# A change to a kernel

A Trainium2 kernel in Tile for eight cores. Each change is traced through the code before it is run; then its result is given, and at the end why.

## The reference

~~~python
import numpy as np
import jax
import jax.numpy as jnp
def _softmax(x, axis=-1):
    return jax.nn.softmax(x, axis=axis)
def _gelu(x):
    return jax.nn.gelu(x, approximate=True)
def _silu(x):
    return jax.nn.silu(x)
def _sigmoid(x):
    return jax.nn.sigmoid(x)
def _layernorm(x, axis=-1, eps=1e-05):
    m = jnp.mean(x, axis=axis, keepdims=True)
    v = jnp.var(x, axis=axis, keepdims=True)
    return (x - m) / jnp.sqrt(v + eps)
def _scatter_add(tgt, idx, src, axis=0):
    return tgt.at[idx].add(src)
def _segment_sum(src, seg, n):
    return jax.ops.segment_sum(src, seg, n)
kernel_name = 'mk_macaron_d1_jaxref_r4_9f8d67'
def setup_float32(seed: int=0):
    np.random.seed(seed)
    _w = jnp.asarray
    def _L0_attn_setup():
        import math
        import jax, jax.numpy as jnp
        import numpy as np
        N_HEAD = 16
        def _rope_cos_sin(l, head_dim):
            scale = jnp.arange(0, head_dim, 2, dtype=jnp.float32)[:head_dim // 2]
            freqs = 1.0 / 10000.0 ** scale
            angles = jnp.arange(l, dtype=jnp.float32)[:, None] * freqs[None, :]
            return (jnp.cos(angles), jnp.sin(angles))
        def _rope_apply(x, cos, sin):
            b, l, h, hd = x.shape
            xp = x.astype(jnp.float32).reshape(b, l, h, hd // 2, 2)
            xr, xi = (xp[..., 0], xp[..., 1])
            c = cos[None, :, None, :]
            s = sin[None, :, None, :]
            out_r = xr * c - xi * s
            out_i = xr * s + xi * c
            out = jnp.stack([out_r, out_i], axis=-1).reshape(b, l, h, hd)
            return out.astype(x.dtype)
        key = jax.random.key(0)
        ks = jax.random.split(key, 9)
        b, l, d = (2, 512, 256)
        sc = 1.0 / math.sqrt(d)
        inp = {'x': jax.random.normal(ks[0], (b, l, d), dtype=jnp.float32), 'Wq': jax.random.normal(ks[1], (d, d), dtype=jnp.float32) * sc, 'bq': jnp.zeros((d,), dtype=jnp.float32), 'Wk': jax.random.normal(ks[2], (d, d), dtype=jnp.float32) * sc, 'bk': jnp.zeros((d,), dtype=jnp.float32), 'Wv': jax.random.normal(ks[3], (d, d), dtype=jnp.float32) * sc, 'bv': jnp.zeros((d,), dtype=jnp.float32), 'Wo': jax.random.normal(ks[4], (d, d), dtype=jnp.float32) * sc, 'bo': jnp.zeros((d,), dtype=jnp.float32)}
        return inp
    _L0_attn_in = _L0_attn_setup()
    def _L0_ffn_setup():
        import jax, jax.numpy as jnp
        import numpy as np
        B, S, H, E, I, K = (2, 512, 256, 8, 256, 2)
        ALPHA, LIMIT = (1.702, 7.0)
        key = jax.random.key(0)
        ks = jax.random.split(key, 5)
        sc = 0.02
        return {'hidden_states': jax.random.normal(ks[0], (B, S, H), jnp.float32), 'router_weight': jax.random.normal(ks[1], (H, E), jnp.float32) * sc, 'gate_up_proj': jax.random.normal(ks[2], (E, H, 2 * I), jnp.float32) * sc, 'gate_up_proj_bias': jnp.zeros((E, 2 * I), jnp.float32), 'down_proj': jax.random.normal(ks[3], (E, I, H), jnp.float32) * sc, 'down_proj_bias': jnp.zeros((E, H), jnp.float32)}
    _L0_ffn_in = _L0_ffn_setup()
    _d = {'L0_attn_x': _L0_attn_in['x'], 'L0_attn_Wq': _L0_attn_in['Wq'], 'L0_attn_bq': _L0_attn_in['bq'], 'L0_attn_Wk': _L0_attn_in['Wk'], 'L0_attn_bk': _L0_attn_in['bk'], 'L0_attn_Wv': _L0_attn_in['Wv'], 'L0_attn_bv': _L0_attn_in['bv'], 'L0_attn_Wo': _L0_attn_in['Wo'], 'L0_attn_bo': _L0_attn_in['bo'], 'L0_ffn_router_weight': _L0_ffn_in['router_weight'], 'L0_ffn_gate_up_proj': _L0_ffn_in['gate_up_proj'], 'L0_ffn_gate_up_proj_bias': _L0_ffn_in['gate_up_proj_bias'], 'L0_ffn_down_proj': _L0_ffn_in['down_proj'], 'L0_ffn_down_proj_bias': _L0_ffn_in['down_proj_bias']}
    _x0 = _d['L0_attn_x']
    _d['L0_attn_x'] = jax.random.normal(jax.random.fold_in(jax.random.key(0), 1), (1, 4096, 256), dtype=_x0.dtype)
    del _x0
    return _d
def reference_float32(L0_attn_x, L0_attn_Wq, L0_attn_bq, L0_attn_Wk, L0_attn_bk, L0_attn_Wv, L0_attn_bv, L0_attn_Wo, L0_attn_bo, L0_ffn_router_weight, L0_ffn_gate_up_proj, L0_ffn_gate_up_proj_bias, L0_ffn_down_proj, L0_ffn_down_proj_bias):
    def _L0_attn_ref(x, Wq, bq, Wk, bk, Wv, bv, Wo, bo):
        import math
        import jax, jax.numpy as jnp
        import numpy as np
        N_HEAD = 16
        def _rope_cos_sin(l, head_dim):
            scale = jnp.arange(0, head_dim, 2, dtype=jnp.float32)[:head_dim // 2]
            freqs = 1.0 / 10000.0 ** scale
            angles = jnp.arange(l, dtype=jnp.float32)[:, None] * freqs[None, :]
            return (jnp.cos(angles), jnp.sin(angles))
        def _rope_apply(x, cos, sin):
            b, l, h, hd = x.shape
            xp = x.astype(jnp.float32).reshape(b, l, h, hd // 2, 2)
            xr, xi = (xp[..., 0], xp[..., 1])
            c = cos[None, :, None, :]
            s = sin[None, :, None, :]
            out_r = xr * c - xi * s
            out_i = xr * s + xi * c
            out = jnp.stack([out_r, out_i], axis=-1).reshape(b, l, h, hd)
            return out.astype(x.dtype)
        b, l, d = x.shape
        h = N_HEAD
        hd = d // h
        q = (x @ Wq + bq).reshape(b, l, h, hd)
        k = (x @ Wk + bk).reshape(b, l, h, hd)
        v = (x @ Wv + bv).reshape(b, l, h, hd)
        cos, sin = _rope_cos_sin(l, hd)
        q = _rope_apply(q, cos, sin)
        k = _rope_apply(k, cos, sin)
        score = jnp.einsum('blhd,bmhd->bhlm', q, k) / math.sqrt(hd)
        ctx = jnp.einsum('bhlm,bmhd->blhd', score, v).reshape(b, l, d)
        return ctx @ Wo + bo
    def _L0_ffn_ref(hidden_states, router_weight, gate_up_proj, gate_up_proj_bias, down_proj, down_proj_bias):
        import jax, jax.numpy as jnp
        import numpy as np
        B, S, H, E, I, K = (2, 512, 256, 8, 256, 2)
        ALPHA, LIMIT = (1.702, 7.0)
        Bt, St, Ht = hidden_states.shape
        x = hidden_states.reshape(-1, Ht)
        T = x.shape[0]
        logits = x @ router_weight
        top_vals, top_idx = jax.lax.top_k(logits, K)
        scores = jax.nn.softmax(top_vals, axis=-1)
        w = jnp.zeros((T, E), x.dtype).at[jnp.arange(T)[:, None], top_idx].set(scores)
        gu = jnp.einsum('th,ehf->tef', x, gate_up_proj) + gate_up_proj_bias
        gate = gu[..., ::2]
        up = gu[..., 1::2]
        gate = jnp.minimum(gate, LIMIT)
        up = jnp.clip(up, -LIMIT, LIMIT)
        glu = gate * jax.nn.sigmoid(gate * ALPHA)
        act = (up + 1.0) * glu
        down = jnp.einsum('tei,eih->teh', act, down_proj) + down_proj_bias
        out = jnp.einsum('te,teh->th', w, down)
        return out.reshape(Bt, St, Ht)
    x = L0_attn_x
    x = x + 0.5 * _L0_ffn_ref(_layernorm(x, axis=-1), L0_ffn_router_weight, L0_ffn_gate_up_proj, L0_ffn_gate_up_proj_bias, L0_ffn_down_proj, L0_ffn_down_proj_bias)
    x = x + _L0_attn_ref(_layernorm(x, axis=-1), L0_attn_Wq, L0_attn_bq, L0_attn_Wk, L0_attn_bk, L0_attn_Wv, L0_attn_bv, L0_attn_Wo, L0_attn_bo)
    x = x + 0.5 * _L0_ffn_ref(_layernorm(x, axis=-1), L0_ffn_router_weight, L0_ffn_gate_up_proj, L0_ffn_gate_up_proj_bias, L0_ffn_down_proj, L0_ffn_down_proj_bias)
    return x
_drawn_inputs = setup_float32
def setup_float32(seed=0):
    import zlib
    import numpy as np
    out = dict(_drawn_inputs(seed))
    spreads = {'L0_attn_bq': (0.0, 0.1),
     'L0_attn_bk': (0.0, 0.1),
     'L0_attn_bv': (0.0, 0.1),
     'L0_attn_bo': (0.0, 0.8),
     'L0_ffn_gate_up_proj_bias': (0.0, 0.685),
     'L0_ffn_down_proj_bias': (0.0, 0.1)}
    factors = {}
    for name, (base, spread) in spreads.items():
        noise = np.random.default_rng([zlib.crc32(name.encode()), seed]).standard_normal(out[name].shape)
        drawn = base * np.exp(spread * noise) if base else spread * noise
        out[name] = jnp.asarray(drawn.astype(out[name].dtype))
    for name, factor in factors.items():
        out[name] = (out[name] * factor).astype(out[name].dtype)
    return out
def setup_inputs():
    return {k: jnp.asarray(v).astype(jnp.bfloat16) for k, v in setup_float32(0).items()}
def reference(**inputs):
    out = reference_float32(**{k: v.astype(jnp.float32) for k, v in inputs.items()})
    return jax.tree.map(lambda v: v.astype(jnp.bfloat16), out)
~~~

## The kernel

This version passes the check below.

~~~python
from contextlib import ExitStack
import numpy as np
import concourse.bass as bass
import concourse.tile as tile
from concourse import dve_ops, mybir
F32 = mybir.dt.float32
BF16 = mybir.dt.bfloat16
U16 = mybir.dt.uint16
I32 = mybir.dt.int32
AF = mybir.ActivationFunctionType
OP = mybir.AluOpType
AX = mybir.AxisListType
NE = 8
H = 256
FF = 512
ALPHA = 1.702
EPS = 1e-5
G1 = [[0, 1], [2, 3]]
G2 = [[0, 1], [2], [3]]
ALL = [list(range(8))]
def input_shard_spec():
    return {"L0_attn_x": (None, ("core_a", "core_b", "hbm"), None)}
def _rope_table():
    freqs = np.array([1.0, 1e-8], np.float32)
    ang = (np.arange(4096, dtype=np.float32)[:, None] * freqs[None, :]).astype(np.float32)
    c, s = np.cos(ang), np.sin(ang)
    tab = np.stack([c[:, 0], c[:, 0], c[:, 1], c[:, 1], -s[:, 0], s[:, 0], -s[:, 1], s[:, 1]], axis=1)
    return np.ascontiguousarray(tab.astype(np.float32).reshape(8, 128, 32))
def _consts():
    import ml_dtypes
    c = np.zeros((128, 128 + 128 + 128 + 1024), np.float32)
    c[:, :128] = np.eye(128)
    for p in range(128):
        g = p // 16
        c[p, 128 + g * 16 : 128 + (g + 1) * 16] = 1.0
    c[:, 256:384] = 1.0
    for e in range(8):
        c[e, 384 + e * 128 : 384 + (e + 1) * 128] = 1.0
    return c.astype(ml_dtypes.bfloat16)
def kernel(tc, ins, outs):
    nc = tc.nc
    x_d = ins["L0_attn_x"]
    out_d = outs[0]
    gu_d = ins["L0_ffn_gate_up_proj"]
    dn_d = ins["L0_ffn_down_proj"]
    gub_d = ins["L0_ffn_gate_up_proj_bias"]
    dnb_d = ins["L0_ffn_down_proj_bias"]
    rt_d = ins["L0_ffn_router_weight"]
    rope_d = nc.inline_tensor(_rope_table(), name="ropetab")
    const_d = nc.inline_tensor(_consts(), name="consttab")
    pid = nc.gpsimd.partition_id()
    ET = mybir.EngineType
    PSUM = bass.MemoryType.PSUM
    with ExitStack() as st:
        cp = st.enter_context(tc.tile_pool(name="const", bufs=1))
        wp = st.enter_context(tc.tile_pool(name="work", bufs=2))
        ap_ = st.enter_context(tc.tile_pool(name="act", bufs=6))
        sp = st.enter_context(tc.tile_pool(name="small", bufs=4))
        ps_gu = st.enter_context(tc.tile_pool(name="psgu", bufs=4, space=PSUM))
        ps_acc = st.enter_context(tc.tile_pool(name="psacc", bufs=2, space=PSUM))
        ps_m = st.enter_context(tc.tile_pool(name="psm", bufs=2, space=PSUM))
        st.enter_context(tc.manual_schedule(engines={ET.PE, ET.Activation, ET.DVE}))
        dz = cp.tile([128, 256], BF16, name="dz")
        nc.vector.memset(dz[:], 0.0)
        def warm(n):
            wz = ps_gu.tile([128, 256], F32, name="wz", tag="gu")
            for _ in range(n):
                nc.tensor.matmul(wz[:], lhsT=dz[:, 0:128], rhs=dz[:], start=True, stop=True)
        nhalf = cp.tile([128, 4], F32, name="nhalf")
        nc.vector.memset(nhalf[:], -0.5)
        c7i = cp.tile([128, 1], F32, name="c7i")
        nc.vector.memset(c7i[:], 7.0)
        c7 = cp.tile([128, 1], F32, name="c7")
        xin = cp.tile([128, 4, H], BF16, name="xin")
        xsrc = x_d[0].rearrange("(p i) d -> p i d", i=4)
        nc.sync.dma_start(out=xin[:, 0:1], in_=xsrc[:, 0:1])
        nc.sync.dma_start(out=xin[:, 1:2], in_=xsrc[:, 1:2])
        cst = cp.tile([128, 1408], BF16, name="cst")
        nc.scalar.dma_start(out=cst[:, 0:128], in_=const_d[:, 0:128])
        rows = cp.tile([16, 256], BF16, name="rows")
        nc.scalar.dma_start(out=rows[:], in_=gub_d[:, :].rearrange("e (c f) -> (e c) f", c=2))
        nc.scalar.activation(c7[:], c7i[:], AF.Silu, scale=ALPHA)
        wgu = cp.tile([128, NE, 2, FF], BF16, name="wgu")
        wdn = cp.tile([128, NE, 2, H], BF16, name="wdn")
        def load_gu(e):
            nc.sync.dma_start(out=wgu[:, e], in_=gu_d[e].rearrange("(k p) f -> p k f", p=128))
        def load_dn(e):
            nc.sync.dma_start(out=wdn[:, e], in_=dn_d[e].rearrange("(k p) f -> p k f", p=128))
        load_gu(0)
        rt = cp.tile([128, 2, NE], BF16, name="rt")
        nc.gpsimd.dma_start(out=rt[:], in_=rt_d[:, :].rearrange("(k p) e -> p k e", p=128))
        nc.sync.dma_start(out=xin[:, 2:4], in_=xsrc[:, 2:4])
        nc.gpsimd.dma_start(out=cst[0:8, 256:], in_=const_d[0:8, 256:])
        dnb = cp.tile([8, H], BF16, name="dnb")
        nc.gpsimd.dma_start(out=dnb[:], in_=dnb_d[:, :])
        load_gu(1)
        load_dn(0)
        for e in range(2, NE):
            load_gu(e)
            load_dn(e - 1)
        load_dn(NE - 1)
        wqkv = cp.tile([128, 2, 3, H], BF16, name="wqkv")
        for j, nme in enumerate(("Wk", "Wv", "Wq")):
            nc.sync.dma_start(out=wqkv[:, :, j, :], in_=ins["L0_attn_" + nme][:, :].rearrange("(k p) f -> p k f", p=128))
        wo = cp.tile([128, 2, H], BF16, name="wo")
        nc.sync.dma_start(out=wo[:], in_=ins["L0_attn_Wo"][:, :].rearrange("(k p) f -> p k f", p=128))
        warm(18)
        ident = cst[:, 0:128]
        mask = cst[:, 128:256]
        ones = cst[0:1, 256:384]
        iota = cp.tile([128, 2, 2, NE], F32, name="iota")
        gb = cp.tile([128, 16], F32, name="gb")
        ub = cp.tile([128, NE, 2], F32, name="ub")
        iota_i = cp.tile([128, 2, 2, NE], I32, name="iota_i")
        nc.gpsimd.iota(iota_i[:], pattern=[[0, 4], [1, NE]], base=0, channel_multiplier=0)
        nc.gpsimd.tensor_copy(iota[:], iota_i[:])
        def bias_cols():
            tb = ps_m.tile([128, 2, 16], BF16, name="tb", tag="m")
            for s in range(2):
                nc.tensor.transpose(tb[:, s, :], rows[0:16, s::2], ident[0:16, 0:16])
            nc.scalar.activation(gb[:], tb[:, 0, :], AF.Copy, scale=ALPHA)
            nc.scalar.activation(ub[:].rearrange("p e c -> p (e c)"), tb[:, 1, :], AF.Copy, bias=1.0)
        def drain(*jobs):
            for job in jobs:
                for _ in job:
                    pass
        def ln_job(srcs, nm, res, crit=False, pre=None):
            nt = len(srcs)
            mvs, rss = [], []
            for a in range(nt):
                if pre:
                    pre(a)
                stats = sp.tile([128, 6], F32, name="stats")
                mv = sp.tile([128, 2], F32, name="mv")
                rs = sp.tile([128, 1], F32, name="rs")
                nc.vector.bn_stats(stats[:], srcs[a])
                nc.vector.bn_aggr(mv[:], stats[:])
                nc.vector.tensor_scalar(rs[:], mv[:, 1:2], EPS, None, OP.add)
                nc.gpsimd.tensor_tensor(rs[:], rs[:], nhalf[:, 0:1], OP.pow)
                mvs.append(mv)
                rss.append(rs)
                yield
            yield
            xn = wp.tile([128, nt, H], BF16, name="xn_" + nm)
            if not crit:
                tp = ps_m.tile([128, nt, 2, 128], BF16, name="tp", tag="m")
            xt = wp.tile([128, nt, 2, 128], BF16, name="xt_" + nm)
            if crit:
                for a in range(nt):
                    nc.vector.tensor_scalar(xn[:, a, :], srcs[a], mvs[a][:, 0:1], rss[a][:], OP.subtract, OP.mult)
                for a in range(nt):
                    tp = ps_m.tile([128, 2, 128], BF16, name="tp1", tag="m")
                    for c in range(2):
                        nc.tensor.transpose(tp[:, c, :], xn[:, a, c * 128 : (c + 1) * 128], ident)
                    if a == 0:
                        nc.scalar.activation(xt[:, a], tp[:], AF.Copy)
                    else:
                        nc.vector.tensor_copy(xt[:, a], tp[:])
                warm(2)
            else:
                for a in range(nt):
                    nc.vector.tensor_scalar(xn[:, a, :], srcs[a], mvs[a][:, 0:1], rss[a][:], OP.subtract, OP.mult)
                yield
                for a in range(nt):
                    for c in range(2):
                        nc.tensor.transpose(tp[:, a, c, :], xn[:, a, c * 128 : (c + 1) * 128], ident)
                yield
                for a in range(nt):
                    nc.scalar.activation(xt[:, a], tp[:, a], AF.Copy)
            res["xt"] = xt
            yield
        def router_job(res, nt):
            xt = res["xt"]
            lg_p = ps_m.tile([128, nt, NE], F32, name="lg_p", tag="m")
            for a in range(nt):
                for k in range(2):
                    nc.tensor.matmul(lg_p[:, a, :], lhsT=xt[:, a, k, :], rhs=rt[:, k, :], start=(k == 0), stop=(k == 1))
            yield
            lg = sp.tile([128, nt, NE], F32, name="lg")
            nc.vector.tensor_copy(lg[:], lg_p[:])
            v8 = sp.tile([128, nt, 8], F32, name="v8")
            i8 = sp.tile([128, nt, 8], U16, name="i8")
            for a in range(nt):
                nc.vector.max(v8[:, a, :], lg[:, a, :])
            vs = sp.tile([128, nt], F32, name="vs")
            nc.vector.tensor_tensor(vs[:], v8[:, :, 0], v8[:, :, 1], OP.add)
            for a in range(nt):
                nc.vector.max_index(i8[:, a, :], v8[:, a, :], lg[:, a, :])
            df = sp.tile([128, nt, NE], F32, name="df")
            nc.vector.scalar_tensor_tensor(df[:], vs[:].unsqueeze(2).to_broadcast([128, nt, NE]), -0.5, lg[:], OP.mult, OP.add)
            th = sp.tile([128, nt, NE], F32, name="th")
            nc.scalar.activation(th[:], df[:], AF.Tanh)
            m2 = sp.tile([128, nt, 2, NE], F32, name="m2")
            nc.vector.tensor_tensor(m2[:], iota[:, :nt], i8[:, :, 0:2].unsqueeze(3).to_broadcast([128, nt, 2, NE]), OP.is_equal)
            m1 = sp.tile([128, nt, NE], F32, name="m1")
            nc.vector.tensor_tensor(m1[:], m2[:, :, 0, :], m2[:, :, 1, :], OP.add)
            yield
            w = sp.tile([128, nt, NE], BF16, name="w")
            nc.vector.scalar_tensor_tensor(w[:], th[:], 1.0, m1[:], OP.add, OP.mult)
            yield
            wt_p = ps_m.tile([8, nt * 128], BF16, name="wt_p", tag="m")
            for a in range(nt):
                nc.tensor.transpose(wt_p[:, a * 128 : (a + 1) * 128], w[:, a, :], ident)
            wt = wp.tile([8, nt * 128], BF16, name="wt")
            nc.scalar.activation(wt[:], wt_p[:], AF.Copy, scale=0.25)
            res["wt"] = wt
            yield
        def ffn(groups, res, preps, post, extra=(), residual=None):
            jobs = list(extra)
            on_pool = {1: (0, 1, 2, 3, 4, 5), 2: (0, 2, 3, 5)}
            on_act = {1: (), 2: (1, 3, 5)}
            done = {}
            wbs, accs, acts, mulq, downq = {}, {}, {}, [], []
            def step():
                for job in list(jobs):
                    try:
                        next(job)
                    except StopIteration:
                        jobs.remove(job)
            def spread(j, e, per):
                if (j, e) in wbs:
                    return
                N = len(groups[j]) * 128
                wb_p = ps_m.tile([128, per, N], F32, name="wb_p", tag="m")
                for z in range(per):
                    nc.tensor.matmul(wb_p[:, z, :], lhsT=cst[0:8, 384 + (e + z) * 128 : 384 + (e + z + 1) * 128], rhs=res[j]["wt"][:], start=True, stop=True)
                wb = wp.tile([128, per, N], BF16, name="wb")
                nc.scalar.activation(wb[:], wb_p[:], AF.Copy, scale=1.0 / ALPHA)
                for z in range(per):
                    wbs[j, e + z] = wb[:, z, :]
            def mul(j, e, sg, u1, nt):
                N = nt * 128
                sw = ap_.tile([128, 2, N], BF16, name="sw")
                nc.vector.scalar_tensor_tensor(sw[:], sg[:], c7[:, 0:1], wbs[j, e].unsqueeze(1).to_broadcast([128, 2, N]), OP.min, OP.mult)
                act = ap_.tile([128, 2, N], BF16, name="act")
                pool = e in on_pool[nt]
                (nc.gpsimd if pool else nc.vector).tensor_tensor(act[:], sw[:], u1[:], OP.mult)
                downq.append((j, e, act, nt))
            def down(j, e, act, nt):
                if e == 0:
                    acc = accs[j] = ps_acc.tile([128, nt, H], F32, name="acc")
                    for a in range(nt):
                        nc.tensor.matmul(acc[:, a, :], lhsT=res[j]["wt"][:, a * 128 : (a + 1) * 128], rhs=dnb[:], start=(a == 0), stop=False, skip_group_check=True)
                        if residual is not None:
                            nc.tensor.matmul(acc[:, a, :], lhsT=ident, rhs=residual[:, groups[j][a], :], start=False, stop=False, skip_group_check=True)
                acc = accs[j]
                for a in range(nt):
                    for c in range(2):
                        nc.tensor.matmul(acc[:, a, :], lhsT=act[:, c, a * 128 : (a + 1) * 128], rhs=wdn[:, e, c, :], start=False, stop=(e == NE - 1 and c == 1), skip_group_check=True)
                if e == NE - 1:
                    jobs.extend(post(j, acc))
            def mms(dst, s, e, xt, nt, split):
                lw = lambda c, k: wgu[:, e, k, c * 256 + s : (c + 1) * 256 : 2]
                for c in range(2):
                    if split:
                        for a in range(nt):
                            for k in range(2):
                                nc.tensor.matmul(dst[:, c, a * 128 : (a + 1) * 128], lhsT=lw(c, k), rhs=xt[:, a, k, :], start=(k == 0), stop=(k == 1))
                    else:
                        for k in range(2):
                            nc.tensor.matmul(dst[:, c, :], lhsT=lw(c, k), rhs=xt[:, :, k, :], start=(k == 0), stop=(k == 1))
            def mul_some(left):
                while len(mulq) > left:
                    mul(*mulq.pop(0))
            for j, g in enumerate(groups):
                nt = len(g)
                N = nt * 128
                per = 4 // nt
                if j + 1 < len(groups):
                    jobs.append(preps[j + 1])
                for e in range(NE):
                    xt = res[j]["xt"]
                    late = j == 0 and e < 3
                    sg = ap_.tile([128, 2, N], BF16, name="sg")
                    u1 = ap_.tile([128, 2, N], BF16, name="u1")
                    if j == 0 and e == 2:
                        while "wt" not in res[0]:
                            step()
                        spread(0, 0, per)
                    lag = 3 if nt == 1 else 2
                    pg = ps_gu.tile([128, 2, N], F32, name="pg", tag="gu")
                    mms(pg, 0, e, xt, nt, False)
                    for c in range(2):
                        nc.scalar.activation(sg[:, c], pg[:, c], AF.Silu, bias=gb[:, e * 2 + c : e * 2 + c + 1], scale=ALPHA)
                    if nt > 1:
                        step()
                    mul_some(2 if late else 0)
                    if len(downq) >= lag:
                        down(*downq.pop(0))
                    pu = ps_gu.tile([128, 2, N], F32, name="pu", tag="gu")
                    mms(pu, 1, e, xt, nt, False)
                    if e in on_act[nt]:
                        ut = ap_.tile([128, 2, N], BF16, name="ut")
                        for c in range(2):
                            nc.scalar.activation(ut[:, c], pu[:, c], AF.Identity, bias=ub[:, e, c : c + 1])
                        nc.vector.tensor_scalar(u1[:], ut[:], 8.0, -6.0, OP.min, OP.max)
                    else:
                        nc.vector.custom_op(dve_ops.TENSOR_ADD_SAT, out=u1[:], in0=pu[:], in1=ub[:, e, :].unsqueeze(2).to_broadcast([128, 2, N]), s0=8.0, s1=-6.0)
                    mulq.append((j, e, sg, u1, nt))
                    if e + 1 < NE and (j > 0 or e > 0):
                        if (e + 1) % per == 0:
                            spread(j, e + 1, per)
                    elif e + 1 == NE and j + 1 < len(groups):
                        step()
                        while preps[j + 1] in jobs:
                            step()
                        spread(j + 1, 0, 4 // len(groups[j + 1]))
                    step()
            mul_some(0)
            while downq:
                down(*downq.pop(0))
            drain(*jobs)
        x1 = cp.tile([128, 4, H], F32, name="x1")
        x2 = cp.tile([128, 4, H], F32, name="x2")
        fin = cp.tile([128, 4, H], BF16, name="fin")
        every = [cp.tile([128, 8, len(g), H], BF16, name=f"every{j}") for j, g in enumerate(G2)]
        qt = cp.tile([128, 4, 2, 128], BF16, name="qt")
        kvcs = []
        def rope4(dst, src, i, eng):
            cc = rope[:, i, 0:4].unsqueeze(1).to_broadcast([128, 16, 4])
            ss = rope[:, i, 4:8].rearrange("p (b c) -> p b c", c=2).unsqueeze(1).to_broadcast([128, 16, 2, 2])
            ra = sp.tile([128, 16, 4], F32, name="ra")
            rb = sp.tile([128, 16, 4], F32, name="rb")
            sw_ = src.rearrange("p h (b c) -> p h b c", c=2)[:, :, :, ::-1]
            eng.tensor_tensor(ra[:], src, cc, OP.mult)
            eng.tensor_tensor(rb[:].rearrange("p h (b c) -> p h b c", c=2), sw_, ss, OP.mult)
            eng.tensor_tensor(dst, ra[:], rb[:], OP.add)
        def kv_job(g, acc, crit):
            nt = len(g)
            res = {}
            if crit:
                warm(10)
            yield from ln_job([acc[:, a, :] for a in range(nt)], "at", res, crit)
            xt = res["xt"]
            for a in range(nt):
                nc.scalar.activation(x1[:, g[a], :], acc[:, a, :], AF.Copy)
            kvl = []
            kr = ap_.tile([128, nt, 16, 16], BF16, name="kr")
            vr = ap_.tile([128, nt, H], BF16, name="vr")
            def evac_kv(a, i):
                kp = kvl[a][0].rearrange("p (h d) -> p h d", d=16)
                nc.scalar.activation(kr[:, a, :, 4:], kp[:, :, 4:], AF.Copy)
                rope4(kr[:, a, :, 0:4], kp[:, :, 0:4], i, nc.vector)
                nc.scalar.activation(vr[:, a, :], kvl[a][1][:], AF.Copy)
            for a, i in enumerate(g):
                kvl.append([ps_gu.tile([128, H], F32, name="kv", tag="gu") for z in range(2)])
                for z in range(2):
                    nc.tensor.matmul(kvl[a][z][:], lhsT=ones, rhs=brow[:, z, :], start=True, stop=False)
                    for k in range(2):
                        nc.tensor.matmul(kvl[a][z][:], lhsT=xt[:, a, k, :], rhs=wqkv[:, k, z, :], start=False, stop=(k == 1))
                if not crit:
                    yield
                    evac_kv(a, i)
                    yield
            if crit:
                for a, i in enumerate(g):
                    evac_kv(a, i)
            if crit:
                warm(3)
            kvp = ps_m.tile([128, 2, 32], F32, name="kvp", tag="m")
            for c in range(2):
                for b in range(4):
                    for a in range(nt):
                        nc.tensor.matmul(kvp[b * 32 : b * 32 + 32, c, :], lhsT=vr[:, a, c * 128 + b * 32 : c * 128 + b * 32 + 32], rhs=kr[:, a, c * 8 + b * 2 : c * 8 + b * 2 + 2, :], start=(a == 0), stop=(a == nt - 1), tile_position=(0, b * 32))
            yield
            kvc = cp.tile([128, 2, 32], F32, name=f"kvc{g[0]}")
            if kvcs:
                nc.vector.tensor_tensor(kvc[:], kvp[:], kvcs[-1][:], OP.add)
            else:
                nc.vector.tensor_copy(kvc[:], kvp[:])
            kvcs.append(kvc)
            yield
            if not crit:
                yield from q_job(g, xt, False)
            else:
                last_x["xt"] = xt
        last_x = {}
        def q_job(g, xt, crit):
            nt = len(g)
            qp = ps_m.tile([128, nt, H], F32, name="qp", tag="m")
            for a, i in enumerate(g):
                nc.tensor.matmul(qp[:, a, :], lhsT=ones, rhs=brow[:, 2, :], start=True, stop=False)
                for k in range(2):
                    nc.tensor.matmul(qp[:, a, :], lhsT=xt[:, a, k, :], rhs=wqkv[:, k, 2, :], start=False, stop=(k == 1))
            yield
            qr = wp.tile([128, nt, 16, 16], BF16, name="qr")
            qv = qp[:].rearrange("p a (h d) -> p a h d", d=16)
            if crit:
                nc.scalar.activation(qr[:, :, :, 4:], qv[:, :, :, 4:], AF.Copy)
                for a, i in enumerate(g):
                    rope4(qr[:, a, :, 0:4], qv[:, a, :, 0:4], i, nc.vector)
            else:
                qf = wp.tile([128, nt, 16, 16], F32, name="qf")
                nc.scalar.activation(qf[:], qv, AF.Copy)
                for a, i in enumerate(g):
                    rope4(qr[:, a, :, 0:4], qf[:, a, :, 0:4], i, nc.gpsimd)
                    nc.gpsimd.tensor_copy(qr[:, a, :, 4:], qf[:, a, :, 4:])
                yield
                yield
            yield
            qt_p = ps_m.tile([128, nt, 2, 128], BF16, name="qt_p", tag="m")
            for a, i in enumerate(g):
                for c in range(2):
                    nc.tensor.transpose(qt_p[:, a, c, :], qr[:, a, c * 8 : (c + 1) * 8, :].rearrange("p h d -> p (h d)"), ident)
            yield
            nc.scalar.activation(qt[:, g[0] : g[-1] + 1], qt_p[:], AF.Copy)
            yield
        ov = out_d[0].rearrange("(r p i) d -> p r i d", r=8, i=4)
        def final_job(j, acc):
            g = G2[j]
            sl = slice(g[0], g[-1] + 1)
            yield
            nc.vector.tensor_tensor(fin[:, sl, :], x2[:, sl, :], acc[:], OP.add)
            ev = every[j]
            with tc.collective(replica_groups=ALL, shared_outs=[ev[:]], sems=1) as ccx:
                (recv,) = ccx.sems
                inc = ccx.remote_dma_broadcast_einops(ev[:].rearrange("p r i d -> p r (i d)"), fin[:, sl, :].rearrange("p i d -> p (i d)"), remote_sem=recv, repeat="R p f -> S p R f")
                ccx.wait_inc(recv, inc, acquire=[ev[:]])
            nc.sync.dma_start(out=ov[:, :, sl, :], in_=ev[:])
        res1 = [{} for _ in G1]
        def prep1(j, crit):
            g = G1[j]
            yield from ln_job([xin[:, i, :] for i in g], "f", res1[j], crit)
            yield from router_job(res1[j], len(g))
        first = prep1(0, True)
        while "xt" not in res1[0]:
            next(first)
        bias_cols()
        next(first)
        def post1(j, acc):
            return [kv_job(G1[j], acc, j == len(G1) - 1)]
        nc.sync.dma_start(out=cst[:, 128:256], in_=const_d[:, 128:256])
        brow = cp.tile([1, 3, H], BF16, name="brow")
        for j, nme in enumerate(("bk", "bv", "bq")):
            nc.gpsimd.dma_start(out=brow[:, j, :], in_=ins["L0_attn_" + nme][:].unsqueeze(0))
        bo = cp.tile([1, H], BF16, name="bo")
        nc.gpsimd.dma_start(out=bo[:], in_=ins["L0_attn_bo"][:].unsqueeze(0))
        rope = cp.tile([128, 4, 8], F32, name="rope")
        nc.gpsimd.dma_start(out=rope[:], in_=rope_d[bass.ds(pid, 1), :, :].rearrange("o p (i c) -> (o p) i c", c=8))
        ffn(G1, res1, [None] + [prep1(j, False) for j in range(1, len(G1))], post1, [first], residual=xin)
        kva = cp.tile([128, 8, 64], F32, name="kva")
        with tc.collective(replica_groups=ALL, shared_outs=[kva[:]], sems=1) as ccx:
            (recv,) = ccx.sems
            inc = ccx.remote_dma_broadcast_einops(kva[:], kvcs[-1][:].rearrange("p c d -> p (c d)"), remote_sem=recv, repeat="R p f -> S p R f")
            ccx.wait_inc(recv, inc, acquire=[kva[:]])
        drain(q_job(G1[-1], last_x["xt"], True))
        warm(8)
        kvs = cp.tile([128, 2, 32], F32, name="kvs")
        nc.vector.tensor_reduce(kvs[:].rearrange("p c d -> p (c d)"), kva[:].rearrange("p r f -> p f r"), axis=AX.X, op=OP.add)
        bdt = cp.tile([128, 2, 4, 32], BF16, name="bdt")
        mm = cp.tile([128, 2, H], BF16, name="mm")
        for c in range(2):
            nc.vector.scalar_tensor_tensor(bdt[:, c], kvs[:, c, :].unsqueeze(1).to_broadcast([128, 4, 32]), 0.25, mask.rearrange("p (j d) -> p j d", d=32), OP.mult, OP.mult)
        for c in range(2):
            mp = ps_m.tile([128, H], F32, name="mp", tag="m")
            nc.tensor.matmul(mp[:], lhsT=bdt[:, c].rearrange("p j d -> p (j d)"), rhs=wo[:, c, :], start=True, stop=True)
            if c == 0:
                nc.scalar.activation(mm[:, 0, :], mp[:], AF.Copy)
            else:
                nc.vector.tensor_copy(mm[:, 1, :], mp[:])
        warm(3)
        res2 = [{} for _ in G2]
        def prep2(j, crit):
            g = G2[j]
            nt = len(g)
            ao = ps_m.tile([128, nt, H], F32, name="ao", tag="m")
            for a, i in enumerate(g):
                nc.tensor.matmul(ao[:, a, :], lhsT=ones, rhs=bo[:], start=True, stop=False)
                for c in range(2):
                    nc.tensor.matmul(ao[:, a, :], lhsT=qt[:, i, c, :], rhs=mm[:, c, :], start=False, stop=(c == 1))
            if crit:
                warm(10)
            def pre(a):
                nc.vector.tensor_tensor(x2[:, g[a], :], x1[:, g[a], :], ao[:, a, :], OP.add)
            yield
            yield from ln_job([x2[:, i, :] for i in g], "f", res2[j], crit, pre)
            yield from router_job(res2[j], nt)
        first = prep2(0, True)
        while "xt" not in res2[0]:
            next(first)
        next(first)
        ffn(G2, res2, [None] + [prep2(j, False) for j in range(1, len(G2))], lambda j, acc: [final_job(j, acc)], [first])
~~~

## The check

Each version is built for the chip and then run in the instruction-level simulator with its race detector on. The run must end, and the outputs must be finite and agree with the reference within bounds. A version can fail by a data race, a semaphore race, a deadlock, NaN or inf, wrong values, a read of memory that it has not written, or a refusal by the build. The simulator fills memory that was never written with NaN and refuses most reads of bytes that still belong to an earlier tile. Tile gives a tile its slot at its first write; tiles of one tag take their slots in the order in which the code first writes them, while other ready work may be reordered; a deadlock over slots is found when the kernel is built.

## Change 1, to the kernel above

~~~diff
--- before.py
+++ after.py
@@ -34,6 +34,7 @@
         g = p // 16
         c[p, 128 + g * 16 : 128 + (g + 1) * 16] = 1.0
     c[:, 256:384] = 1.0
+    c[1:, 256:384] = 0.0
     for e in range(8):
         c[e, 384 + e * 128 : 384 + (e + 1) * 128] = 1.0
     return c.astype(ml_dtypes.bfloat16)
@@ -90,9 +91,13 @@
         rt = cp.tile([128, 2, NE], BF16, name="rt")
         nc.gpsimd.dma_start(out=rt[:], in_=rt_d[:, :].rearrange("(k p) e -> p k e", p=128))
         nc.sync.dma_start(out=xin[:, 2:4], in_=xsrc[:, 2:4])
+        nc.vector.memset(cst[:, 256:], 0.0)
         nc.gpsimd.dma_start(out=cst[0:8, 256:], in_=const_d[0:8, 256:])
-        dnb = cp.tile([8, H], BF16, name="dnb")
-        nc.gpsimd.dma_start(out=dnb[:], in_=dnb_d[:, :])
+        dnb = cp.tile([128, H], BF16, name="dnb")
+        nc.vector.memset(dnb[:], 0.0)
+        nc.gpsimd.dma_start(out=dnb[0:8, :], in_=dnb_d[:, :])
+        wts = [[cp.tile([128, len(g) * 128], BF16, name=f"wt{f}{j}") for j, g in enumerate(G)] for f, G in enumerate((G1, G2))]
+        nc.vector.memset(wts[0][0][:], 0.0)
         load_gu(1)
         load_dn(0)
         for e in range(2, NE):
@@ -107,7 +112,7 @@
         warm(18)
         ident = cst[:, 0:128]
         mask = cst[:, 128:256]
-        ones = cst[0:1, 256:384]
+        ones = cst[:, 256:384]
         iota = cp.tile([128, 2, 2, NE], F32, name="iota")
         gb = cp.tile([128, 16], F32, name="gb")
         ub = cp.tile([128, NE, 2], F32, name="ub")
@@ -201,13 +206,12 @@
             wt_p = ps_m.tile([8, nt * 128], BF16, name="wt_p", tag="m")
             for a in range(nt):
                 nc.tensor.transpose(wt_p[:, a * 128 : (a + 1) * 128], w[:, a, :], ident)
-            wt = wp.tile([8, nt * 128], BF16, name="wt")
-            nc.scalar.activation(wt[:], wt_p[:], AF.Copy, scale=0.25)
-            res["wt"] = wt
+            nc.scalar.activation(res["w8"][0:8, :], wt_p[:], AF.Copy, scale=0.25)
+            res["wt"] = res["w8"]
             yield
         def ffn(groups, res, preps, post, extra=(), residual=None):
-            jobs = list(extra)
-            on_pool = {1: (0, 1, 2, 3, 4, 5), 2: (0, 2, 3, 5)}
+            jobs = []
+            on_pool = {1: (1, 2, 3, 4, 5), 2: (2, 3, 4, 5)}
             on_act = {1: (), 2: (1, 3, 5)}
             done = {}
             wbs, accs, acts, mulq, downq = {}, {}, {}, [], []
@@ -223,7 +227,7 @@
                 N = len(groups[j]) * 128
                 wb_p = ps_m.tile([128, per, N], F32, name="wb_p", tag="m")
                 for z in range(per):
-                    nc.tensor.matmul(wb_p[:, z, :], lhsT=cst[0:8, 384 + (e + z) * 128 : 384 + (e + z + 1) * 128], rhs=res[j]["wt"][:], start=True, stop=True)
+                    nc.tensor.matmul(wb_p[:, z, :], lhsT=cst[:, 384 + (e + z) * 128 : 384 + (e + z + 1) * 128], rhs=res[j]["wt"][:], start=True, stop=True)
                 wb = wp.tile([128, per, N], BF16, name="wb")
                 nc.scalar.activation(wb[:], wb_p[:], AF.Copy, scale=1.0 / ALPHA)
                 for z in range(per):
@@ -266,17 +270,15 @@
                 nt = len(g)
                 N = nt * 128
                 per = 4 // nt
-                if j + 1 < len(groups):
-                    jobs.append(preps[j + 1])
                 for e in range(NE):
+                    if j + 1 < len(groups) and e == (2 if j == 0 else 0):
+                        jobs.append(preps[j + 1])
+                    if j == 0 and e == 1:
+                        jobs.extend(extra)
                     xt = res[j]["xt"]
                     late = j == 0 and e < 3
                     sg = ap_.tile([128, 2, N], BF16, name="sg")
                     u1 = ap_.tile([128, 2, N], BF16, name="u1")
-                    if j == 0 and e == 2:
-                        while "wt" not in res[0]:
-                            step()
-                        spread(0, 0, per)
                     lag = 3 if nt == 1 else 2
                     pg = ps_gu.tile([128, 2, N], F32, name="pg", tag="gu")
                     mms(pg, 0, e, xt, nt, False)
@@ -284,7 +286,10 @@
                         nc.scalar.activation(sg[:, c], pg[:, c], AF.Silu, bias=gb[:, e * 2 + c : e * 2 + c + 1], scale=ALPHA)
                     if nt > 1:
                         step()
-                    mul_some(2 if late else 0)
+                    if j == 0 and e == 2:
+                        spread(0, per, per)
+                    if not late:
+                        mul_some(1 if j == 0 and e == 3 else 0)
                     if len(downq) >= lag:
                         down(*downq.pop(0))
                     pu = ps_gu.tile([128, 2, N], F32, name="pu", tag="gu")
@@ -297,7 +302,13 @@
                     else:
                         nc.vector.custom_op(dve_ops.TENSOR_ADD_SAT, out=u1[:], in0=pu[:], in1=ub[:, e, :].unsqueeze(2).to_broadcast([128, 2, N]), s0=8.0, s1=-6.0)
                     mulq.append((j, e, sg, u1, nt))
-                    if e + 1 < NE and (j > 0 or e > 0):
+                    if late:
+                        mul_some(2)
+                    if j == 0 and e == 1:
+                        while "wt" not in res[0]:
+                            step()
+                        spread(0, 0, per)
+                    elif e + 1 < NE and (j > 0 or e > 0):
                         if (e + 1) % per == 0:
                             spread(j, e + 1, per)
                     elif e + 1 == NE and j + 1 < len(groups):
@@ -309,7 +320,8 @@
             mul_some(0)
             while downq:
                 down(*downq.pop(0))
-            drain(*jobs)
+            drain(jobs.pop())
+            return jobs
         x1 = cp.tile([128, 4, H], F32, name="x1")
         x2 = cp.tile([128, 4, H], F32, name="x2")
         fin = cp.tile([128, 4, H], BF16, name="fin")
@@ -417,7 +429,7 @@
                 inc = ccx.remote_dma_broadcast_einops(ev[:].rearrange("p r i d -> p r (i d)"), fin[:, sl, :].rearrange("p i d -> p (i d)"), remote_sem=recv, repeat="R p f -> S p R f")
                 ccx.wait_inc(recv, inc, acquire=[ev[:]])
             nc.sync.dma_start(out=ov[:, :, sl, :], in_=ev[:])
-        res1 = [{} for _ in G1]
+        res1 = [{"w8": w_} for w_ in wts[0]]
         def prep1(j, crit):
             g = G1[j]
             yield from ln_job([xin[:, i, :] for i in g], "f", res1[j], crit)
@@ -425,26 +437,32 @@
         first = prep1(0, True)
         while "xt" not in res1[0]:
             next(first)
+        next(first)
         bias_cols()
+        next(first)
         next(first)
         def post1(j, acc):
             return [kv_job(G1[j], acc, j == len(G1) - 1)]
         nc.sync.dma_start(out=cst[:, 128:256], in_=const_d[:, 128:256])
-        brow = cp.tile([1, 3, H], BF16, name="brow")
+        for w_ in wts[0][1:] + wts[1]:
+            nc.gpsimd.memset(w_[:], 0.0)
+        brow = cp.tile([128, 3, H], BF16, name="brow")
+        nc.gpsimd.memset(brow[:], 0.0)
+        bo = cp.tile([128, H], BF16, name="bo")
+        nc.gpsimd.memset(bo[:], 0.0)
         for j, nme in enumerate(("bk", "bv", "bq")):
-            nc.gpsimd.dma_start(out=brow[:, j, :], in_=ins["L0_attn_" + nme][:].unsqueeze(0))
-        bo = cp.tile([1, H], BF16, name="bo")
-        nc.gpsimd.dma_start(out=bo[:], in_=ins["L0_attn_bo"][:].unsqueeze(0))
+            nc.gpsimd.dma_start(out=brow[0:1, j, :], in_=ins["L0_attn_" + nme][:].unsqueeze(0))
+        nc.gpsimd.dma_start(out=bo[0:1, :], in_=ins["L0_attn_bo"][:].unsqueeze(0))
         rope = cp.tile([128, 4, 8], F32, name="rope")
         nc.gpsimd.dma_start(out=rope[:], in_=rope_d[bass.ds(pid, 1), :, :].rearrange("o p (i c) -> (o p) i c", c=8))
-        ffn(G1, res1, [None] + [prep1(j, False) for j in range(1, len(G1))], post1, [first], residual=xin)
+        rest = ffn(G1, res1, [None] + [prep1(j, False) for j in range(1, len(G1))], post1, [first], residual=xin)
         kva = cp.tile([128, 8, 64], F32, name="kva")
         with tc.collective(replica_groups=ALL, shared_outs=[kva[:]], sems=1) as ccx:
             (recv,) = ccx.sems
             inc = ccx.remote_dma_broadcast_einops(kva[:], kvcs[-1][:].rearrange("p c d -> p (c d)"), remote_sem=recv, repeat="R p f -> S p R f")
             ccx.wait_inc(recv, inc, acquire=[kva[:]])
-        drain(q_job(G1[-1], last_x["xt"], True))
-        warm(8)
+        drain(*rest, q_job(G1[-1], last_x["xt"], True))
+        warm(4)
         kvs = cp.tile([128, 2, 32], F32, name="kvs")
         nc.vector.tensor_reduce(kvs[:].rearrange("p c d -> p (c d)"), kva[:].rearrange("p r f -> p f r"), axis=AX.X, op=OP.add)
         bdt = cp.tile([128, 2, 4, 32], BF16, name="bdt")
@@ -459,7 +477,7 @@
             else:
                 nc.vector.tensor_copy(mm[:, 1, :], mp[:])
         warm(3)
-        res2 = [{} for _ in G2]
+        res2 = [{"w8": w_} for w_ in wts[1]]
         def prep2(j, crit):
             g = G2[j]
             nt = len(g)
@@ -479,4 +497,6 @@
         while "xt" not in res2[0]:
             next(first)
         next(first)
+        next(first)
+        next(first)
         ffn(G2, res2, [None] + [prep2(j, False) for j in range(1, len(G2))], lambda j, acc: [final_job(j, acc)], [first])
~~~

### Trace

1. Hunks in order.
- `_consts`: rows 1.. of columns 256:384 become 0.
- Loads: `cst[:, 256:]` memset before its DMA; `dnb` grows to 128 rows with a memset; new tiles `wts` (wt00, wt01, wt10..wt12); wt00 memset on DVE.
- `ones` becomes 128 rows.
- `router_job`: writes rows 0:8 of `res["w8"]`; the rotating `wt` tag goes.
- `ffn`: `jobs = []`, and `on_pool` changes.
- `spread`: contracts over 128 rows.
- Loop: `preps[j + 1]` enters at e = 2 for j = 0 (e = 0 otherwise), `extra` at e = 1; the places of `spread` and `mul_some` move.
- End of `ffn`: `drain(jobs.pop())`, `return jobs`.
- Priming: more `next(first)` in both phases; `bias_cols` one step later.
- `brow` and `bo`: 128 rows with memsets.
- Phase 1 end: `rest` is drained after the collective; `warm(8)` becomes `warm(4)`.

2. Are the 128-row contractions clean? `spread` multiplies `cst[:, 384+...]` by `res[j]["wt"]`. Rows 8..127 of cst come from `nc.vector.memset(cst[:, 256:], 0.0)`, rows 0..7 from the later DMA. wt00 rows 8.. come from the DVE memset, the other four from `nc.gpsimd.memset(w_[:], 0.0)`. dnb, brow and bo are zeroed whole and then loaded in their top rows. Every row has a writer, so 0 × 0 adds nothing. `ones` has row 0 at 1 (DMA row 0), rows 1..7 at 0 (constant) and the rest at 0 (memset). The overlapping memset and DMA pairs are ordinary tile dependencies. Operands start at partition 0, and GpSimd touches only SBUF here. Values agree with the narrow form.

3. Space: wts adds 512+512+512+256+256 = 2048 bytes per partition and removes 2 × 512. The other widened tiles already took their bytes on every partition. Growth is small.

4. Does `first` arrive in the right state? After "xt" appears, the first `next` does the router matmuls, the second lg to m1, the third w. In `ffn`, `jobs.extend(extra)` at e = 1 and the mid `step()` does wt_p and sets "wt", so `while "wt" not in res[0]` falls through. PSUM tag "m": lg_p and tb take the two tp1 slots, whose copies are already emitted; wt_p waits for lg_p's DVE copy, which is issued earlier. No cycle appears.

5. wb slots (2), j = 0, per = 2. End of e = 1: spread(0,0). e = 2: spread(0,2); then `mul_some(2)` with queue [0,1,2] does mul 0. e = 3: `mul_some(1)` does mul 1, then spread(0,4) reuses the slot of experts 0,1, both consumed. e = 4: mul 2, 3. e = 5: mul 4, then spread(0,6) reuses a free slot. e = 7: spread(1,0) reuses the slot of 4,5, consumed by mul 5 at e = 6. Every wbs key exists before its mul.

6. The removed wait: `drain(*jobs)` ran all remaining jobs in list order; now only the last is run inside `ffn`. Question: in phase 1, is the kv job of group [0,1] far enough along when the kv job of [2,3] runs? The latter reads `if kvcs:` while the code is being traced, so trace order decides the values.

7. When is kv_job(0) posted? downq: e = 2 → [0]; e = 3 → [0,1], down 0; e = 4 → [1,2,3], down 1; e = 5 down 2; e = 6 down 3; e = 7 down 4, leaving [5,6]. j = 1, e = 0: mul 7, down 5; e = 1: down 6; e = 2: down 7, which calls `jobs.extend(post(j, acc))`. In that trip the mid `step()` (nt = 2) has already passed, since it stands before `down`.

8. Steps it receives: e = 2 end: 1. e = 3 to 7: two each, 10. At e = 7 the branch `elif e + 1 == NE and j + 1 < len(groups)` is false for j = 1, so no extra steps run. Neither `mul_some(0)` nor the downq loop steps. Total 11.

9. Yields of the non-critical kv_job: `ln_job` gives two in its stats loop (1, 2), a bare one (3), after xn (4), after the transposes (5), after the xt copies (6). Then per a: after the kv matmuls and after evac_kv, so 7, 8 for a = 0 and 9, 10 for a = 1. The kvp matmuls end at yield 11. Only the twelfth `next` runs `kvcs.append(kvc)`. After 11 steps kvcs is still empty.

10. Now the last down (1,7) appends the critical kv_job(1), and `jobs.pop()` returns exactly that one. It is drained whole: at `if kvcs:` the list is empty, so `nc.vector.tensor_copy(kvc[:], kvp[:])` runs and kvc2 holds only tiles 2 and 3. kvcs = [kvc2]. `rest` is [kv_job(0)].

11. The collective then sends `kvcs[-1][:]`, which is kvc2 alone. Only afterwards does `drain(*rest, ...)` resume kv_job(0), which adds kvp to kvc2 into kvc0; nothing reads kvc0. So kva, kvs, bdt and mm lack half of every core's rows, those of tiles 0 and 1: 2048 of 4096 tokens are missing from the K-V sum. In the earlier order kv_job(0) finished first and kvc2 held the total. The attention term is linear in this sum, so its error is of the order of the term itself, finite, and reaches every output row.

12. Could a slot deadlock come sooner? kvp of job 0 keeps one "m" slot until its DVE read, traced after kv_job(1). In between, tp1 (a = 0), tp1 (a = 1) and the second kvp need slots. Slots are taken from a free pool, so the other slot serves all three in turn: the ACT copy frees it, then the DVE copy, and the last kvp is read by the DVE tensor_copy. The cycle would need strict rotation, which the printed lines do not show; it remains a small residue.

13. Remaining places. Phase 2: the last job is final_job(2). Earlier final jobs need two steps and get them: group 0's last down falls in j = 1 and group 1's in j = 2, each with steps following. `rest` does complete x1 (done at step 7) and qt for tiles 0,1 before `prep2` reads them. The `on_pool` change moves only which engine multiplies in SBUF.

14. Weighing: the operand widening and the priming are sound. The shortened drain leaves kv_job(0) one step short of its append, fixed by trace-time counting and independent of schedule, so the broadcast is half a sum. The forecast is finite but wrong outputs, with a slot deadlock as the lesser possibility.

Verdict before the run: it gives wrong values (chance of passing: 5 in 100).

### Result

The version gave wrong values.

~~~text
AssertionError: relative error 5.148261e-01 > 2e-2
assert 0.5148260788471675 < 0.02
~~~

## Trying a fix

Steps 8 to 11 found this fault: kv_job(0) gets 11 steps, and only its twelfth `next` appends to `kvcs`, so kvc2 is sent with half the sum, which fits the message's 0.5148 against 0.02. The line at fault is `drain(jobs.pop())`. The repair owes one more step before it.

~~~diff
--- before.py
+++ after.py
@@ -321,4 +321,5 @@
             while downq:
                 down(*downq.pop(0))
+            step()
             drain(jobs.pop())
             return jobs
~~~

The added `step()` visits kv_job(0) first, so kvc0 is appended before kv_job(1) reaches `if kvcs:`, and kvc2 then holds all four tiles. kv_job(1) only reaches its first yield and is still last for `jobs.pop()`; in phase 2 final_job(2) likewise. The kvp slot of job 0 is also freed earlier. The query part stays in `rest`. What remains is a race or slot fault behind the wrong values, which looks small. Chance of passing: 90 in 100.

The patched version passed the check.

The pass confirms that one more step before the last job is popped restores the full sum. The patch cures the fault and keeps the deferred query work. It gives up only independence from a count: another lag, tile count or yield in `ln_job` could leave `kvcs` empty again. Phase 2 drops the list that `ffn` returns, safe only while the earlier final jobs have ended. The patched version was not run on a chip.

## Why change 1 failed

The rule that decides it comes from the code: `kvcs` is a Python list, and both `if kvcs:` and `kvcs[-1]` act in trace order, so no semaphore or tile dependency can supply a sum that was not yet appended. The first kernel has the same lines, protected by `drain(*jobs)`, which ran the jobs in the order in which they were posted.

A chip would be harmed too: the emitted instructions compute half a sum.

The trace in hindsight. Steps 7 to 11 decided it, and their counts hold against the code. The passing run bears them out: the patched version differs by one step and sends the full sum.

Step 12 left a doubt about how slots of tag "m" are handed out. The first result removes the deadlock that it feared, since the version was built and its run reached a comparison of values. The clean zero rows of step 2 gave no NaN, as stated there, and the pass supports their values. The trace named no second fault, and none showed once the first was mended.

To carry over. When a change finishes only some pending generator jobs before a collective, count each job's yields against the steps it receives, and check that every list or running sum the later job and the collective read has already been filled at trace time.
